# A change to a kernel

A Trainium2 kernel in Tile. Each change is traced through the code before it is run; then its result is given, and at the end why.

## The inputs

From the reference program:

~~~python
kernel_name = 'mk_adj_resnorm_d2_adj_64_6da680'
def setup_inputs(seed: int = 0):
    np.random.seed(seed)
    _w = jnp.asarray
    def _rec_inputs():
        import jax
        import jax.numpy as jnp
        _gk = jax.random.key(seed)
        x = -9.806e-05 + 1 * jax.random.normal(jax.random.fold_in(_gk, 1), (4096, 64), jnp.float32)
        _a = jax.random.bernoulli(jax.random.fold_in(_gk, 2), 0.00390625, (4096, 4096))
        _af = _a.astype(jnp.float32)
        adj = _af
        return x, adj
    x, adj = _rec_inputs()
    def _L0_gnn_setup():
        import jax, jax.numpy as jnp
        import numpy as np
        N, D_IN, D_OUT = (8192, 64, 64)
        MAX_NEIGH = 100
        DECAY = 0.5
        key = jax.random.key(seed)
        k1, k2, k3, k4 = jax.random.split(key, 4)
        stdv = 1.0 / np.sqrt(D_OUT)
        inputs = {'input': jax.random.normal(k1, (N, D_IN), dtype=jnp.float32), 'adj': jax.random.randint(k2, (N, N), 0, 2).astype(jnp.float32), 'weight': jax.random.uniform(k3, (D_IN, D_OUT), minval=-stdv, maxval=stdv, dtype=jnp.float32), 'bias': jax.random.uniform(k4, (D_OUT,), minval=-stdv, maxval=stdv, dtype=jnp.float32)}
        return inputs
    _L0_gnn_all = _L0_gnn_setup()
    _L0_gnn_in = {k: v for k, v in _L0_gnn_all.items() if k in ('weight', 'bias', )}
    del _L0_gnn_all
    def _L1_gnn_setup():
        import jax, jax.numpy as jnp
        import numpy as np
        N, D_IN, D_OUT = (16384, 64, 64)
        AVG_DEG = 32.0
        L2_EPS = 1e-12
        key = jax.random.key(seed)
        kx, ka, kw, kb = jax.random.split(key, 4)
        X = jax.random.normal(kx, (N, D_IN), dtype=jnp.float32)
        adj = (jax.random.uniform(ka, (N, N)) < AVG_DEG / N).astype(jnp.float32)
        bound = 1.0 / np.sqrt(2 * D_IN)
        W = jax.random.uniform(kw, (2 * D_IN, D_OUT), dtype=jnp.float32, minval=-bound, maxval=bound)
        b = jax.random.uniform(kb, (D_OUT,), dtype=jnp.float32, minval=-bound, maxval=bound)
        return {'X': X, 'adj': adj, 'W': W, 'b': b}
    _L1_gnn_all = _L1_gnn_setup()
    _L1_gnn_in = {k: v for k, v in _L1_gnn_all.items() if k in ('W', 'b', )}
    del _L1_gnn_all
    return {
        "x": x,
        "adj": adj,
        "L0_gnn_weight": _L0_gnn_in["weight"],
        "L0_gnn_bias": _L0_gnn_in["bias"],
        "L1_gnn_W": _L1_gnn_in["W"],
        "L1_gnn_b": _L1_gnn_in["b"],
    }
~~~

## The kernel

This version passes the check below.

~~~python
from collections import defaultdict
from contextlib import ExitStack
import concourse.bass as bass
import concourse.tile as tile
from concourse import mybir
from concourse.bass import ts
from concourse._compat import with_exitstack
F32 = mybir.dt.float32
BF16 = mybir.dt.bfloat16
FP16 = mybir.dt.float16
F8 = mybir.dt.float8e4
I16 = mybir.dt.int16
I32 = mybir.dt.int32
AF = mybir.ActivationFunctionType
ALU = mybir.AluOpType
AX = mybir.AxisListType
PE = mybir.EngineType.PE
ACT = mybir.EngineType.Activation
DVE = mybir.EngineType.DVE
POOL = mybir.EngineType.Pool
SP = mybir.EngineType.SP
P = 128
R = 512
TB = R // P
KB = 4
H = P // 2
MAX_NEIGH = 100
STEP = 128.0
W_EXP = 127 - MAX_NEIGH
LO = 2048.0
LN_EPS = 1e-5
L2_EPS = 1e-12
QUOTA = 4
KEPT = 4
@with_exitstack
def adj_resnorm_kernel(
    ctx: ExitStack,
    tc: tile.TileContext,
    x: bass.AP,
    x_pairs: bass.AP,
    adjT: bass.AP,
    w0: bass.AP,
    b0: bass.AP,
    w1: bass.AP,
    b1: bass.AP,
    out: bass.AP,
):
    nc = tc.nc
    D = w0.shape[0]
    NG, NK = adjT.shape[0], adjT.shape[1]
    NB = NK * KB
    NH = 2 * NB
    NS = NG * NK
    PSUM = bass.MemoryType.PSUM
    const = ctx.enter_context(tc.tile_pool(name="const", bufs=1))
    a16p = ctx.enter_context(tc.tile_pool(name="a16", bufs=23))
    a8p = ctx.enter_context(tc.tile_pool(name="a8", bufs=KEPT * (NK - KEPT)))
    wp = ctx.enter_context(tc.tile_pool(name="wp", bufs=2))
    epi = ctx.enter_context(tc.tile_pool(name="epi", bufs=2))
    one = ctx.enter_context(tc.tile_pool(name="one", bufs=3))
    small = ctx.enter_context(tc.tile_pool(name="small", bufs=2))
    ps_v = ctx.enter_context(tc.tile_pool(name="ps_v", bufs=2, space=PSUM))
    ps_a = ctx.enter_context(tc.tile_pool(name="ps_a", bufs=1, space=PSUM))
    ps_m = ctx.enter_context(tc.tile_pool(name="ps_m", bufs=2, space=PSUM))
    ctx.enter_context(tc.manual_schedule(engines={PE, ACT, DVE, POOL, SP}))
    chunks = []
    for g in range(NG):
        n = 1 if g == 0 else 2 if g < 4 else 4
        chunks += [[(g, k) for k in range(k0, k0 - n, -1)] for k0 in range(NK - 1, -1, -n)]
    steps = [s for c in chunks for s in c]
    when = {s: i for i, s in enumerate(steps)}
    A = [[None] * NK for _ in range(NG)]
    loads = iter(steps)
    def load_next(n=1, pieces=1):
        for _ in range(n):
            s = next(loads, None)
            if s is None:
                return
            g, k = s
            a = a16p.tile([P, KB, R], BF16, tag="a16", name=f"a16_{g}_{k}")
            for h in range(pieces):
                qs = slice(h * KB // pieces, (h + 1) * KB // pieces)
                nc.gpsimd.dma_start(out=a[:, qs, :], in_=adjT[g, k][:, qs, :])
            A[g][k] = a
    x1 = const.tile([P, NB, D], F32, name="x1")
    xhl = const.tile([P, NB, 2 * D], FP16, name="xhl")
    x1hl = const.tile([P, NB, 2 * D], FP16, name="x1hl")
    c1 = const.tile([P, NB, D], F32, name="c1")
    xp = c1
    def load_xp(k):
        nc.gpsimd.dma_start(out=xp[:, ts(k, KB), :], in_=x_pairs[:, ts(k, KB), :])
    def load_x(g):
        nc.gpsimd.dma_start(out=x1[:, ts(g, TB), :], in_=x[:, ts(g, TB), :])
    load_next(1, pieces=2)
    dist = epi.tile([P, P], I32, tag="hT", name="dist")
    nc.gpsimd.iota(dist, [[1, P]], base=0, channel_multiplier=-1)
    load_next()
    of_p = epi.tile([P, P], I32, tag="y", name="of_p")
    nc.gpsimd.iota(of_p, [[2, KB], [2 * KB, 16], [1, 2]], base=0, channel_multiplier=-1)
    of_m = epi.tile([P, P], I32, tag="z", name="of_m")
    nc.gpsimd.iota(of_m, [[4, 2], [1, 2], [2 * KB, 16], [2, 2]], base=0, channel_multiplier=-1)
    load_xp(NK - 1)
    for k in range(NK - 2, 2, -1):
        load_next()
        load_xp(k)
    idle = epi.tile([P, R], BF16, tag="near", name="idle")
    nc.vector.memset(idle, 0.0)
    PW = 2 * NK - 2
    pick = const.tile([P, PW + 32], BF16, name="pick")
    nc.vector.memset(pick, 0.0)
    nc.vector.memset(pick[0:H, PW : PW + 1], 1.0)
    nc.vector.memset(pick[H:P, PW + 1 : PW + 2], 1.0)
    ones = const.tile([P, 1], BF16, name="ones")
    nc.vector.memset(ones, 1.0)
    zero = const.tile([P, 1], F32, name="zero")
    nc.vector.memset(zero, 0.0)
    eps_ln = const.tile([P, 1], F32, name="eps_ln")
    nc.vector.memset(eps_ln, LN_EPS)
    ident = const.tile([P, P], F32, name="ident")
    nc.vector.tensor_scalar(ident, dist, 0.0, None, ALU.is_equal)
    has = epi.tile([P, P], BF16, tag="sq", name="has")
    nc.vector.tensor_scalar(has, of_p, 0.0, None, ALU.is_equal)
    past = epi.tile([P, P], BF16, tag="hT", name="past")
    nc.vector.tensor_scalar(past, of_m, 0.0, None, ALU.is_lt)
    mine = const.tile([P, 2 * NK, H], BF16, name="mine")
    for q in range(KB):
        rows = slice(q * 32, (q + 1) * 32)
        one_hot = ident[rows, q * 32 : q * 32 + 2 * NK].unsqueeze(2).to_broadcast([32, 2 * NK, H])
        if q % 2:
            nc.scalar.mul(mine[rows], one_hot, STEP)
        else:
            nc.vector.tensor_scalar(mine[rows], one_hot, STEP, None, ALU.mult)
    tri = const.tile([P, H], BF16, name="tri")
    for c in range(2):
        rows = slice(c * H, (c + 1) * H)
        nc.vector.tensor_scalar(tri[rows], dist[rows, rows], 0.0, -STEP, ALU.is_lt, ALU.mult)
        nc.vector.scalar_tensor_tensor(
            tri[rows], ident[rows, rows], STEP * MAX_NEIGH, tri[rows], ALU.mult, ALU.add
        )
    most = const.tile([P, 1], F32, name="most")
    nc.vector.memset(most, MAX_NEIGH)
    less = const.tile([P, 1], F32, name="less")
    nc.vector.memset(less, -STEP * MAX_NEIGH)
    w0_sb = const.tile([P, D], F32, name="w0_sb")
    wn_sb = const.tile([P, D], F32, name="wn_sb")
    w1_sb = const.tile([D + 1, 2 * D], F32, name="w1_sb")
    b0_sb = const.tile([P, D], F32, name="b0_sb")
    part = {}
    deg = const.tile([P, NB], F32, name="deg")
    least = const.tile([P, NB], F32, name="least")
    power = const.tile([P, 2 * TB], F32, name="power")
    nc.vector.memset(power, -0.5)
    x1T = const.tile([D + 1, R], F32, name="x1T")
    nc.vector.memset(x1T[D : D + 1, :], 1.0)
    def load_weights():
        nc.sync.dma_start(out=w0_sb[0:D, :], in_=w0)
        nc.sync.dma_start(out=w0_sb[D:P, :], in_=w0)
        nc.sync.dma_start(out=b0_sb, in_=b0.partition_broadcast(P))
        nc.sync.dma_start(out=w1_sb[0:D, 0:D], in_=w1[0:D, :])
        nc.sync.dma_start(out=w1_sb[0:D, D : 2 * D], in_=w1[D : 2 * D, :])
        nc.sync.dma_start(out=w1_sb[D : D + 1, 0:D], in_=b1[None, :])
        nc.sync.dma_start(out=wn_sb[0:D, :], in_=w1[D : 2 * D, :])
        nc.sync.dma_start(out=wn_sb[D:P, :], in_=w1[D : 2 * D, :])
    xrs = {}
    def split_x(k):
        bs = ts(k, KB)
        nc.scalar.copy(xhl[:, bs, 0:D], xp[:, bs, :])
        xrs[k] = epi.tile([P, KB, D], F32, tag="z", name=f"xr_{k}")
        nc.gpsimd.tensor_tensor(xrs[k], xp[:, bs, :], xhl[:, bs, 0:D], ALU.subtract)
    def split_x_low(k):
        nc.vector.tensor_scalar(xhl[:, ts(k, KB), D : 2 * D], xrs[k], LO, None, ALU.mult)
    def prepare():
        nc.vector.tensor_scalar(w0_sb[0:D, :], w0_sb[0:D, :], 2.0**W_EXP, None, ALU.mult)
        nc.vector.tensor_scalar(w0_sb[D:P, :], w0_sb[D:P, :], 2.0**W_EXP / LO, None, ALU.mult)
        nc.vector.memset(w1_sb[D : D + 1, D : 2 * D], 0.0)
    def prepare_last():
        nc.vector.tensor_scalar(wn_sb[D:P, :], wn_sb[D:P, :], 1.0 / LO, None, ALU.mult)
    def add_b0(g):
        xs = x1[:, ts(g, TB), :]
        nc.gpsimd.tensor_tensor(xs, xs, b0_sb.unsqueeze(1).to_broadcast([P, TB, D]), ALU.add)
    cnt = {}
    cs = {}
    near = {}
    def count(g, k, first, last):
        if first:
            cnt[g] = ps_m.tile([P, R], F32, tag="m", name=f"cnt_{g}_{k}")
        for q in range(KB):
            nc.tensor.matmul(
                cnt[g][q * 32 : (q + 1) * 32, :],
                lhsT=pick[:, PW - 2 * k : PW - 2 * k + 32],
                rhs=A[g][k][:, q, :],
                start=first,
                stop=last,
            )
        if last:
            new = one.tile([P, R], BF16, tag="cs", name=f"cs_{g}_{k}")
            if g in cs:
                nc.vector.tensor_tensor(new, cnt[g], cs[g], ALU.add)
            else:
                nc.vector.tensor_copy(new, cnt[g])
            cs[g] = new
    def spread(g, k):
        pr = ps_m.tile([P, R], F32, tag="m", name=f"rep_{g}_{k}")
        nc.tensor.matmul(pr, lhsT=further, rhs=cs[g], start=True, stop=True)
        near[g] = epi.tile([P, R], BF16, tag="near", name=f"near_{g}_{k}")
        nc.scalar.activation(near[g], pr, AF.Relu, bias=most, scale=-1.0)
    halves = [slice(0, H), slice(H, P)]
    def weigh(g, k, nr):
        w = wp.tile([P, KB, R], I16, tag="w", name=f"w_{g}_{k}")
        v = [ps_v.tile([P, 2, R], F32, tag="v", name=f"v_{g}_{k}_{i}") for i in range(2)]
        for i in range(2):
            for r in range(2):
                for c in range(2):
                    nc.tensor.matmul(
                        v[i][halves[c], r, :],
                        lhsT=tri[halves[r], :],
                        rhs=A[g][k][halves[r], 2 * i + c, :],
                        start=True,
                        stop=False,
                    )
        for i in range(2):
            for r in range(2):
                rows = slice((2 * i + r) * 32, (2 * i + r + 1) * 32)
                nc.tensor.matmul(
                    v[i][:, r, :],
                    lhsT=mine[rows, 2 * k : 2 * k + 2, :],
                    rhs=nr[rows, :],
                    start=False,
                    stop=True,
                )
        nc.scalar.activation(w[:, 0:2, :], v[0], AF.Relu, bias=less)
        nc.vector.tensor_scalar(w[:, 2:4, :], v[1], -STEP * MAX_NEIGH, 0.0, ALU.add, ALU.max)
        return w
    acc0 = {}
    def gather(g, k, w):
        if k == NK - 1:
            acc0[g] = ps_a.tile([P, R], F32, tag="acc0", name=f"acc0_{g}")
        for q in range(KB):
            b = k * KB + q
            nc.tensor.matmul(
                acc0[g],
                lhsT=xhl[:, b, :],
                rhs=w[:, q, :].bitcast(BF16),
                start=(k, q) == (NK - 1, 0),
                stop=(k, q) == (0, KB - 1),
            )
    def second(acc, g, b, first, last):
        nc.tensor.matmul(acc, lhsT=x1hl[:, b, :], rhs=A[g][b // KB][:, b % KB, :], start=first, stop=last)
    to_keep = [(g, k, h) for g in range(KEPT) for k in range(NK - 1, KEPT - 1, -1) for h in range(2)]
    kept = {}
    def keep_next():
        if not to_keep:
            return
        g, k, h = to_keep.pop(0)
        if h == 0:
            kept[g, k] = a8p.tile([P, KB, R], F8, tag="a8", name=f"a8_{g}_{k}")
        qs = slice(h * KB // 2, (h + 1) * KB // 2)
        nc.scalar.copy(kept[g, k][:, qs, :], A[g][k][:, qs, :], saturate=False)
        if h == 1:
            A[g][k] = kept[g, k]
    jobs = [(0, 0, 2), (1, 0, 2), (2, 0, 2), (3, 0, 3), (2, 2, 4), (0, 2, 4), (1, 2, 4)]
    jobs += [(4, 0, 4), (5, 0, 5), (6, 0, 3)]
    have = {g: 0 for g in range(NG)}
    acc1 = {}
    todo = [(g, b, b == k0 * KB, b == k1 * KB - 1) for g, k0, k1 in jobs for b in range(k0 * KB, k1 * KB)]
    def ready(i, g, b):
        k = b // KB
        return i >= NK * (k + 1) + 6 and i >= when[g, k]
    def evict_part(g):
        acc = acc1.pop(g)
        if g in part:
            nc.vector.tensor_tensor(part[g], acc, part[g], ALU.add)
        else:
            part[g] = const.tile([P, R], F32, name=f"part_{g}")
            nc.vector.tensor_copy(part[g], acc)
    def some_sums(i, n):
        done = None
        while n and todo and done is None and ready(i, todo[0][0], todo[0][1]):
            g, b, first, last = todo.pop(0)
            if first:
                acc1[g] = ps_a.tile([P, R], F32, tag="acc1", name=f"acc_part_{g}_{b}")
            second(acc1[g], g, b, first, last)
            have[g] = b // KB + 1
            n -= 1
            if last:
                done = g
        return done
    ep = {}
    def root_a(v, eps, name):
        s = small.tile([P, v.shape[1]], F32, tag="s", name=f"s_{name}")
        nc.scalar.activation(s, v, AF.Sqrt, bias=eps)
        return s
    def root_b(s, v, eps, name):
        q = small.tile([P, v.shape[1]], F32, tag="q", name=f"q_{name}")
        nc.vector.tensor_tensor(q, s, s, ALU.mult)
        nc.vector.scalar_tensor_tensor(q, q, eps, v, ALU.add, ALU.add)
        r = small.tile([P, v.shape[1]], F32, tag="r", name=f"r_{name}")
        nc.vector.reciprocal(q, q)
        nc.vector.scalar_tensor_tensor(r, s, 2.0, q, ALU.mult, ALU.mult)
        return r
    def root_p(v, eps, name, tag):
        n = v.shape[1]
        r = small.tile([P, n], F32, tag=tag, name=f"{tag}_{name}")
        if eps:
            nc.gpsimd.tensor_scalar(r, v, eps, None, ALU.add)
            v = r
        nc.gpsimd.tensor_tensor(r, v, power[:, 0:n], ALU.pow)
        return r
    def moments(y, name):
        n = y.shape[1]
        st = small.tile([P, n, 6], F32, tag="st", name=f"st_{name}")
        mv = small.tile([P, n, 2], F32, tag="mv", name=f"mv_{name}")
        for t in range(n):
            nc.vector.bn_stats(st[:, t, :], y[:, t, :])
        for t in range(n):
            nc.vector.bn_aggr(mv[:, t, :], st[:, t, :])
        return mv
    def first_hT(g):
        ep["hT", g] = epi.tile([P, R], F32, tag="hT", name=f"hT0_{g}")
        nc.scalar.copy(ep["hT", g], acc0[g])
    def first_pz(g):
        pz = ep["pz", g] = ps_m.tile([P, TB, D + 1], F32, tag="m", name=f"pz0_{g}")
        for t in range(TB):
            nc.tensor.matmul(pz[:, t, 0:D], lhsT=ep["hT", g][:, ts(t, P)], rhs=w0_sb, start=True, stop=True)
        for t in range(TB):
            nc.tensor.matmul(pz[:, t, D : D + 1], lhsT=cs[g][:, ts(t, P)], rhs=ones, start=True, stop=True)
    def first_y(g):
        pz = ep["pz", g]
        y = ep["y", g] = epi.tile([P, TB, D], F32, tag="y", name=f"y0_{g}")
        nc.vector.tensor_tensor(y, pz[:, :, 0:D], x1[:, ts(g, TB), :], ALU.add)
        nc.vector.tensor_scalar(deg[:, ts(g, TB)], pz[:, :, D], 1.0, 1.0, ALU.add, ALU.max)
    def first_mv(g):
        ep["mv", g] = moments(ep["y", g], f"l0_{g}")
    def first_least(g):
        m = least[:, ts(g, TB)]
        nc.vector.tensor_scalar(m, deg[:, ts(g, TB)], L2_EPS, None, ALU.mult)
        nc.vector.tensor_tensor(m, m, m, ALU.mult)
    def first_s(g):
        ep["s", g] = root_a(ep["mv", g][:, :, 1], eps_ln, f"l0_{g}")
    def first_r(g):
        ep["r", g] = root_b(ep["s", g], ep["mv", g][:, :, 1], eps_ln, f"l0_{g}")
    def first_x1(g):
        mv, y, r = ep["mv", g], ep["y", g], ep["r", g]
        for t in range(TB):
            nc.vector.tensor_scalar(
                x1[:, g * TB + t, :], y[:, t, :], mv[:, t, 0:1], r[:, t : t + 1], ALU.subtract, ALU.mult
            )
    def first_hi(g):
        nc.scalar.copy(x1hl[:, ts(g, TB), 0:D], x1[:, ts(g, TB), :])
    def first_xl(g):
        xl = ep["xl", g] = epi.tile([P, TB, D], F32, tag="z", name=f"xl_{g}")
        nc.vector.tensor_tensor(xl, x1[:, ts(g, TB), :], x1hl[:, ts(g, TB), 0:D], ALU.subtract)
    def first_lo(g):
        nc.scalar.mul(x1hl[:, ts(g, TB), D : 2 * D], ep["xl", g], LO)
    def first_px(g):
        px = ep["px", g] = ps_m.tile([D, R], F32, tag="m", name=f"px_{g}")
        for t in range(TB):
            nc.tensor.transpose(px[:, ts(t, P)], x1[:, g * TB + t, :], ident)
    def first_x1T(g):
        nc.scalar.copy(x1T[0:D, :], ep["px", g])
    def first_pu(g):
        pu = ep["pu", g] = ps_m.tile([P, TB, 2 * D], F32, tag="m", name=f"pu_{g}")
        for t in range(TB):
            nc.tensor.matmul(pu[:, t, :], lhsT=x1T[:, ts(t, P)], rhs=w1_sb, start=True, stop=True)
    def first_c1(g):
        pu = ep["pu", g]
        t1 = epi.tile([P, TB, D], F32, tag="sq", name=f"t1_{g}")
        nc.vector.tensor_tensor(t1, pu[:, :, 0:D], deg[:, ts(g, TB)].unsqueeze(2).to_broadcast([P, TB, D]), ALU.mult)
        nc.vector.tensor_tensor(c1[:, ts(g, TB), :], pu[:, :, D : 2 * D], t1, ALU.add)
    hooks = defaultdict(list)
    def at(i, engine, fn, *args):
        hooks[i, engine].append((fn, args))
    def run(i, engine):
        for fn, args in hooks.pop((i, engine), []):
            fn(*args)
    for k in range(NK):
        i = when[0, k]
        at(i, POOL, split_x, k)
        at(i, DVE, split_x_low, k)
    at(NK - 2, DVE, prepare)
    at(2 * NK + 2, DVE, prepare_last)
    for g in range(NG):
        at(NK * g + 3, POOL, load_x, g)
        at(NK * g + 7, POOL, add_b0, g)
    for g in range(NG - 1):
        i = NK * (g + 1)
        at(i + 1, ACT, first_hT, g)
        at(i + 1, PE, first_pz, g)
        at(i + 2, DVE, first_y, g)
        at(i + 2, DVE, first_mv, g)
        at(i + 3, "ACT, late", first_s, g)
        at(i + 4, DVE, first_r, g)
        at(i + 4, DVE, first_x1, g)
        at(i + 5, ACT, first_hi, g)
        at(i + 5, DVE, first_xl, g)
        at(i + 5, PE, first_px, g)
        at(i + 6, ACT, first_lo, g)
        at(i + 6, ACT, first_x1T, g)
        at(i + 6, PE, first_pu, g)
        at(i + 6, DVE, first_least, g)
        at(i + 8, DVE, first_c1, g)
    pi = ps_m.tile([P, R], F32, tag="m", name="pi")
    for i in range(12):
        nc.tensor.matmul(pi, lhsT=idle[:, 0:P], rhs=idle, start=True, stop=True)
    pf = ps_m.tile([P, P], F32, tag="m", name="pf")
    nc.tensor.matmul(pf, lhsT=has[0:NH, :], rhs=past[0:NH, :], start=True, stop=True)
    further = const.tile([P, P], BF16, name="further")
    nc.vector.tensor_copy(further, pf)
    count(0, NK - 1, True, True)
    nc.vector.memset(w0_sb, 0.0)
    load_weights()
    spread(0, NK - 1)
    held = None
    for c, chunk in enumerate(chunks):
        ahead = chunks[c + 1] if c + 1 < len(chunks) else []
        n, m = len(chunk), len(ahead)
        shares = [ahead[i * m // n : (i + 1) * m // n] for i in range(n)]
        for i in range(0, n - 1, 2):
            shares[i : i + 2] = [shares[i] + shares[i + 1], []]
        nr = near[chunk[0][0]]
        for (g, k), share in zip(chunk, shares):
            i = when[g, k]
            run(i, ACT)
            run(i, POOL)
            load_next()
            if i < 3:
                load_xp(2 - i)
            w = weigh(g, k, nr) if i == 0 else None
            for s in share:
                count(*s, s == ahead[0], s == ahead[-1])
            w = w or weigh(g, k, nr)
            run(i, "ACT, late")
            done = some_sums(i, QUOTA)
            if share and share[-1] == ahead[-1]:
                spread(*ahead[-1])
            if i >= NK:
                keep_next()
            if held is not None:
                gather(*held)
            held = (g, k, w)
            run(i, PE)
            run(i, DVE)
            if done is not None:
                evict_part(done)
    assert not todo
    L = NG - 1
    acc = {}
    a_half, b_half = slice(0, R // 2), slice(R // 2, R)
    def own(g, b0, b1):
        for b in range(b0, b1):
            second(acc[g], g, b, b == have[g] * KB, b == NB - 1)
    def own_half(rows, b0, b1):
        for b in range(b0, b1):
            nc.tensor.matmul(
                acc[L, rows.start],
                lhsT=x1hl[:, b, :],
                rhs=A[L][b // KB][:, b % KB, rows],
                start=b == 0,
                stop=b == NB - 1,
            )
    def last_hT(g):
        ep["hT", g] = epi.tile([P, R], F32, tag="hT", name=f"hT1_{g}")
        if g in part:
            nc.vector.tensor_tensor(ep["hT", g], acc[g], part[g], ALU.add)
        else:
            nc.scalar.copy(ep["hT", g], acc[g])
    def half_hT(rows):
        if rows.start == 0:
            ep["hT", L] = epi.tile([P, R], F32, tag="hT", name=f"hT1_{L}")
        nc.scalar.copy(ep["hT", L][:, rows], acc[L, rows.start])
    def unit(*slabs):
        return "_".join(map(str, slabs)), [g * TB + t for g in slabs for t in range(TB)]
    def half_unit(h):
        return f"{L}{'ab'[h]}", [L * TB + 2 * h, L * TB + 2 * h + 1]
    def spans(bs):
        for t in range(0, len(bs), TB):
            n = min(TB, len(bs) - t)
            yield slice(t, t + n), slice(bs[t], bs[t] + n)
    def last_pz(u):
        name, bs = u
        pz = ep["pz1", name] = ps_m.tile([P, len(bs), D], F32, tag="m", name=f"pz1_{name}")
        for t, b in enumerate(bs):
            h = ep["hT", b // TB]
            nc.tensor.matmul(pz[:, t, :], lhsT=h[:, ts(b % TB, P)], rhs=wn_sb, start=True, stop=True)
    def last_z(u):
        name, bs = u
        z = ep["z", name] = epi.tile([P, len(bs), D], F32, tag="z", name=f"z_{name}")
        for t, c in spans(bs):
            nc.vector.tensor_tensor(z[:, t, :], ep["pz1", name][:, t, :], c1[:, c, :], ALU.add)
    def last_sq(u, on_act):
        name, bs = u
        z = ep["z", name]
        sq = ep["sq", name] = epi.tile([P, len(bs), D], F32, tag="sq", name=f"sq_{name}")
        if on_act:
            nc.scalar.activation(sq, z, AF.Relu)
            nc.scalar.activation(sq, sq, AF.Square)
        else:
            nc.vector.scalar_tensor_tensor(sq, z, 0.0, z, ALU.max, ALU.mult)
    def last_ss(u):
        name, bs = u
        ss = ep["ss", name] = small.tile([P, len(bs)], F32, tag="ss", name=f"ss_{name}")
        nc.vector.tensor_reduce(ss, ep["sq", name], AX.X, ALU.add)
        for t, c in spans(bs):
            nc.vector.tensor_tensor(ss[:, t], ss[:, t], least[:, c], ALU.max)
    def last_rn(u, on_pool):
        name, bs = u
        ss = ep["ss", name]
        if on_pool:
            ep["rn", name] = root_p(ss, None, name, "rn")
        else:
            ep["rn", name] = root_b(root_a(ss, zero, f"n_{name}"), ss, zero, f"n_{name}")
    def last_y(u, on_pool):
        name, bs = u
        n = len(bs)
        y = ep["y1", name] = epi.tile([P, n, D], F32, tag="y", name=f"y1_{name}")
        rn = ep["rn", name].unsqueeze(2).to_broadcast([P, n, D])
        nc.vector.scalar_tensor_tensor(y, ep["z", name], 0.0, rn, ALU.max, ALU.mult)
        engine = nc.gpsimd if on_pool else nc.vector
        for t, c in spans(bs):
            engine.tensor_tensor(y[:, t, :], y[:, t, :], x1[:, c, :], ALU.add)
    def last_mv(u):
        name, bs = u
        ep["mv1", name] = moments(ep["y1", name], f"l1_{name}")
    def last_r(u, on_pool):
        name, bs = u
        mv = ep["mv1", name]
        if not on_pool:
            s1 = root_a(mv[:, :, 1], eps_ln, f"l1_{name}")
            ep["r1", name] = root_b(s1, mv[:, :, 1], eps_ln, f"l1_{name}")
            return
        r = ep["r1", name] = root_p(mv[:, :, 1], LN_EPS, name, "r1")
        off = ep["off", name] = small.tile([P, len(bs)], F32, tag="off", name=f"off_{name}")
        nc.gpsimd.tensor_tensor(off, mv[:, :, 0], r, ALU.mult)
        nc.gpsimd.tensor_scalar(off, off, -1.0, None, ALU.mult)
    def last_o(u, on_act):
        name, bs = u
        y, mv, r = ep["y1", name], ep["mv1", name], ep["r1", name]
        o = wp.tile([P, len(bs), D], F32, tag="w", name=f"o_{name}")
        for t in range(len(bs)):
            if on_act:
                off = ep["off", name]
                nc.scalar.activation(
                    o[:, t, :], y[:, t, :], AF.Identity, bias=off[:, t : t + 1], scale=r[:, t : t + 1]
                )
            else:
                nc.vector.tensor_scalar(
                    o[:, t, :], y[:, t, :], mv[:, t, 0:1], r[:, t : t + 1], ALU.subtract, ALU.mult
                )
        for t, c in spans(bs):
            g, c0 = divmod(c.start, TB)
            nc.sync.dma_start(out=out[g][:, c0 : c0 + c.stop - c.start, :], in_=o[:, t, :])
    gather(*held)
    run(NS, DVE)
    first_hT(L)
    va = ps_v.tile([P, 2, R], F32, tag="v", name="va")
    vb = ps_v.tile([P, 2, R], F32, tag="v", name="vb")
    def acc_of(g, tag, rows=R, name=None):
        return ps_a.tile([P, rows], F32, tag=tag, name=f"acc_right_{name or g}")
    acc.update({5: va[:, 0, :], 2: vb[:, 0, :], 1: va[:, 1, :], 4: vb[:, 1, :]})
    acc[0] = acc_of(0, "acc1")
    last = L * KB
    own(5, 20, 24)
    first_pz(L)
    first_y(L)
    first_mv(L)
    first_s(L)
    first_r(L)
    first_x1(L)
    first_hi(L)
    first_xl(L)
    first_lo(L)
    first_least(L)
    own(5, 24, last)
    own(2, 16, last)
    first_px(L)
    first_x1T(L)
    own(0, 16, 24)
    own(5, last, NB)
    last_hT(5)
    own(2, last, NB)
    last_hT(2)
    first_pu(L)
    first_c1(L)
    u = unit(5, 2)
    last_pz(u)
    own(0, 24, NB)
    last_z(u)
    last_sq(u, True)
    last_hT(0)
    last_ss(u)
    last_rn(u, True)
    own(1, 16, NB)
    last_hT(1)
    last_y(u, True)
    own(4, 16, 24)
    v = unit(0, 1)
    last_pz(v)
    own(4, 24, NB)
    last_mv(u)
    last_r(u, True)
    last_z(v)
    last_sq(v, True)
    last_hT(4)
    last_ss(v)
    last_rn(v, True)
    last_o(u, True)
    acc[3] = acc_of(3, "acc0")
    own(3, 12, NB)
    last_y(v, True)
    last_hT(3)
    acc[6] = acc_of(6, "acc1")
    own(6, 12, 20)
    u = unit(4, 3)
    last_pz(u)
    last_mv(v)
    last_r(v, True)
    last_z(u)
    last_sq(u, True)
    last_o(v, True)
    own(6, 20, NB)
    last_ss(u)
    last_rn(u, True)
    last_hT(6)
    acc[L, 0] = acc_of(L, "acc0", R // 2, "7a")
    own_half(a_half, 0, NB // 4)
    v = unit(6)
    last_pz(v)
    own_half(a_half, NB // 4, NB)
    last_z(v)
    last_sq(v, False)
    last_y(u, True)
    last_ss(v)
    last_rn(v, True)
    half_hT(a_half)
    acc[L, R // 2] = acc_of(L, "acc1", R // 2, "7b")
    own_half(b_half, 0, NB // 2)
    last_y(v, False)
    last_mv(u)
    last_r(u, True)
    last_o(u, True)
    u, w = half_unit(0), half_unit(1)
    last_pz(u)
    own_half(b_half, NB // 2, NB)
    last_mv(v)
    last_r(v, True)
    last_z(u)
    last_sq(u, False)
    last_ss(u)
    last_rn(u, True)
    half_hT(b_half)
    last_pz(w)
    last_o(v, True)
    last_y(u, False)
    last_z(w)
    last_sq(w, False)
    last_ss(w)
    last_mv(u)
    last_r(u, True)
    last_rn(w, False)
    last_y(w, False)
    last_o(u, True)
    last_mv(w)
    last_r(w, False)
    last_o(w, False)
_INS = ["x", "x_pairs", "adjT", "L0_gnn_weight", "L0_gnn_bias", "L1_gnn_W", "L1_gnn_b"]
def kernel(**inputs):
    import numpy as np
    import concourse.bacc as bacc
    from concourse.bass_utils import run_bass_kernel_spmd
    n, d = inputs["x"].shape
    arrays = dict(inputs)
    a = np.asarray(arrays.pop("adj")).reshape(n // R, R, n // (KB * P), KB, P)
    arrays["adjT"] = a.transpose(0, 2, 4, 3, 1)
    v = np.asarray(inputs["x"])
    arrays["x"] = v.reshape(n // P, P, d).transpose(1, 0, 2)
    v = v.reshape(n // (2 * P), 2, 2, P // 2, d)
    arrays["x_pairs"] = v.transpose(1, 3, 0, 2, 4).reshape(P, n // P, d)
    nc = bacc.Bacc("TRN2", target_bir_lowering=False, num_devices=1)
    sent, args = {}, []
    for name in _INS:
        v = np.ascontiguousarray(arrays[name])
        sent[f"in_{name}_dram"] = v
        args.append(nc.dram_tensor(f"in_{name}_dram", v.shape, mybir.dt.from_np(v.dtype), kind="ExternalInput").ap())
    args.append(nc.dram_tensor("out_0_dram", (n // R, P, TB, d), F32, kind="ExternalOutput").ap())
    with tile.TileContext(nc) as tc:
        adj_resnorm_kernel(tc, *args)
    r = run_bass_kernel_spmd(nc, [sent], core_ids=[0])
    o = r.results[0]["out_0_dram"]
    return np.ascontiguousarray(o.transpose(0, 2, 1, 3)).reshape(n, d)
~~~

## The check

Each version is built for the chip and then run in the instruction-level simulator with its race detector on. The run must end, and the outputs must be finite and agree with the reference within bounds. A version can fail by a data race, a semaphore race, a deadlock, NaN or inf, wrong values, a read of memory that it has not written, or a refusal by the build. The simulator fills memory that was never written with NaN and refuses most reads of bytes that still belong to an earlier tile. Tile gives a tile its slot at its first write; tiles of one tag take their slots in the order in which the code first writes them, while other ready work may be reordered; a deadlock over slots is found when the kernel is built.

## Change 1, to the kernel above

~~~diff
--- before.py
+++ after.py
@@ -65,8 +65,11 @@
     ctx.enter_context(tc.manual_schedule(engines={PE, ACT, DVE, POOL, SP}))
     chunks = []
     for g in range(NG):
-        n = 1 if g == 0 else 2 if g < 4 else 4
-        chunks += [[(g, k) for k in range(k0, k0 - n, -1)] for k0 in range(NK - 1, -1, -n)]
+        sizes = {0: [1] * 8, 1: [1] * 4 + [2] * 2, 2: [2] * 4, 3: [2] * 4}.get(g, [4] * 2)
+        k = NK
+        for n in sizes:
+            chunks.append([(g, k - 1 - i) for i in range(n)])
+            k -= n
     steps = [s for c in chunks for s in c]
     when = {s: i for i, s in enumerate(steps)}
     A = [[None] * NK for _ in range(NG)]
@@ -122,6 +125,7 @@
     nc.vector.tensor_scalar(has, of_p, 0.0, None, ALU.is_equal)
     past = epi.tile([P, P], BF16, tag="hT", name="past")
     nc.vector.tensor_scalar(past, of_m, 0.0, None, ALU.is_lt)
+    nc.scalar.activation(zero, zero, AF.Sqrt)
     mine = const.tile([P, 2 * NK, H], BF16, name="mine")
     for q in range(KB):
         rows = slice(q * 32, (q + 1) * 32)
@@ -143,22 +147,28 @@
     nc.vector.memset(less, -STEP * MAX_NEIGH)
     w0_sb = const.tile([P, D], F32, name="w0_sb")
     wn_sb = const.tile([P, D], F32, name="wn_sb")
-    w1_sb = const.tile([D + 1, 2 * D], F32, name="w1_sb")
+    w1_sb = const.tile([P, 2 * D], F32, name="w1_sb")
+    w1_parts = const.tile([P, 3, 2 * D], BF16, name="w1_parts")
+    b1_parts = const.tile([P, TB, D], BF16, name="b1_parts")
+    nc.vector.memset(b1_parts, 0.0)
     b0_sb = const.tile([P, D], F32, name="b0_sb")
+    b1_sb = epi.tile([P, D], F32, tag="y", name="b1_sb")
     part = {}
     deg = const.tile([P, NB], F32, name="deg")
     least = const.tile([P, NB], F32, name="least")
     power = const.tile([P, 2 * TB], F32, name="power")
     nc.vector.memset(power, -0.5)
-    x1T = const.tile([D + 1, R], F32, name="x1T")
-    nc.vector.memset(x1T[D : D + 1, :], 1.0)
+    x1T = const.tile([P, R], FP16, name="x1T")
+    ident16 = const.tile([P, P], FP16, name="ident16")
+    nc.vector.tensor_copy(ident16, ident)
     def load_weights():
         nc.sync.dma_start(out=w0_sb[0:D, :], in_=w0)
         nc.sync.dma_start(out=w0_sb[D:P, :], in_=w0)
         nc.sync.dma_start(out=b0_sb, in_=b0.partition_broadcast(P))
-        nc.sync.dma_start(out=w1_sb[0:D, 0:D], in_=w1[0:D, :])
-        nc.sync.dma_start(out=w1_sb[0:D, D : 2 * D], in_=w1[D : 2 * D, :])
-        nc.sync.dma_start(out=w1_sb[D : D + 1, 0:D], in_=b1[None, :])
+        for h in range(2):
+            for c in range(2):
+                nc.sync.dma_start(out=w1_sb[h * D : (h + 1) * D, c * D : (c + 1) * D], in_=w1[c * D : (c + 1) * D, :])
+        nc.sync.dma_start(out=b1_sb, in_=b1.partition_broadcast(P))
         nc.sync.dma_start(out=wn_sb[0:D, :], in_=w1[D : 2 * D, :])
         nc.sync.dma_start(out=wn_sb[D:P, :], in_=w1[D : 2 * D, :])
     xrs = {}
@@ -172,9 +182,22 @@
     def prepare():
         nc.vector.tensor_scalar(w0_sb[0:D, :], w0_sb[0:D, :], 2.0**W_EXP, None, ALU.mult)
         nc.vector.tensor_scalar(w0_sb[D:P, :], w0_sb[D:P, :], 2.0**W_EXP / LO, None, ALU.mult)
-        nc.vector.memset(w1_sb[D : D + 1, D : 2 * D], 0.0)
     def prepare_last():
         nc.vector.tensor_scalar(wn_sb[D:P, :], wn_sb[D:P, :], 1.0 / LO, None, ALU.mult)
+        nc.vector.tensor_scalar(w1_sb[D:P, :], w1_sb[D:P, :], 1.0 / LO, None, ALU.mult)
+        for j in range(3):
+            nc.vector.tensor_copy(w1_parts[:, j, :], w1_sb)
+            if j < 2:
+                nc.vector.tensor_tensor(w1_sb, w1_sb, w1_parts[:, j, :], ALU.subtract)
+    def prepare_b1():
+        for j in range(3):
+            nc.vector.tensor_copy(
+                b1_parts[j * 32 : j * 32 + 1], b1_sb[j * 32 : j * 32 + 1].unsqueeze(1).to_broadcast([1, TB, D])
+            )
+            if j < 2:
+                high = epi.tile([P, D], BF16, tag="sq", name=f"b1_high_{j}")
+                nc.vector.tensor_copy(high, b1_sb)
+                nc.vector.tensor_tensor(b1_sb, b1_sb, high, ALU.subtract)
     def add_b0(g):
         xs = x1[:, ts(g, TB), :]
         nc.gpsimd.tensor_tensor(xs, xs, b0_sb.unsqueeze(1).to_broadcast([P, TB, D]), ALU.add)
@@ -248,14 +271,17 @@
         nc.tensor.matmul(acc, lhsT=x1hl[:, b, :], rhs=A[g][b // KB][:, b % KB, :], start=first, stop=last)
     to_keep = [(g, k, h) for g in range(KEPT) for k in range(NK - 1, KEPT - 1, -1) for h in range(2)]
     kept = {}
-    def keep_next():
+    def keep_next(i):
         if not to_keep:
             return
         g, k, h = to_keep.pop(0)
         if h == 0:
             kept[g, k] = a8p.tile([P, KB, R], F8, tag="a8", name=f"a8_{g}_{k}")
         qs = slice(h * KB // 2, (h + 1) * KB // 2)
-        nc.scalar.copy(kept[g, k][:, qs, :], A[g][k][:, qs, :], saturate=False)
+        if i % 4 == 3:
+            nc.vector.tensor_copy(kept[g, k][:, qs, :], A[g][k][:, qs, :], saturate=False)
+        else:
+            nc.scalar.copy(kept[g, k][:, qs, :], A[g][k][:, qs, :], saturate=False)
         if h == 1:
             A[g][k] = kept[g, k]
     jobs = [(0, 0, 2), (1, 0, 2), (2, 0, 2), (3, 0, 3), (2, 2, 4), (0, 2, 4), (1, 2, 4)]
@@ -265,7 +291,7 @@
     todo = [(g, b, b == k0 * KB, b == k1 * KB - 1) for g, k0, k1 in jobs for b in range(k0 * KB, k1 * KB)]
     def ready(i, g, b):
         k = b // KB
-        return i >= NK * (k + 1) + 6 and i >= when[g, k]
+        return i >= NK * (k + 1) + 7 and i >= when[g, k]
     def evict_part(g):
         acc = acc1.pop(g)
         if g in part:
@@ -306,10 +332,11 @@
             v = r
         nc.gpsimd.tensor_tensor(r, v, power[:, 0:n], ALU.pow)
         return r
-    def moments(y, name):
+    def moments(y, name, mv=None):
         n = y.shape[1]
         st = small.tile([P, n, 6], F32, tag="st", name=f"st_{name}")
-        mv = small.tile([P, n, 2], F32, tag="mv", name=f"mv_{name}")
+        if mv is None:
+            mv = small.tile([P, n, 2], F32, tag="mv", name=f"mv_{name}")
         for t in range(n):
             nc.vector.bn_stats(st[:, t, :], y[:, t, :])
         for t in range(n):
@@ -353,15 +380,19 @@
     def first_lo(g):
         nc.scalar.mul(x1hl[:, ts(g, TB), D : 2 * D], ep["xl", g], LO)
     def first_px(g):
-        px = ep["px", g] = ps_m.tile([D, R], F32, tag="m", name=f"px_{g}")
+        px = ep["px", g] = ps_m.tile([P, R], FP16, tag="m", name=f"px_{g}")
         for t in range(TB):
-            nc.tensor.transpose(px[:, ts(t, P)], x1[:, g * TB + t, :], ident)
+            nc.tensor.transpose(px[:, ts(t, P)], x1hl[:, g * TB + t, :], ident16)
     def first_x1T(g):
-        nc.scalar.copy(x1T[0:D, :], ep["px", g])
+        nc.scalar.copy(x1T, ep["px", g])
     def first_pu(g):
         pu = ep["pu", g] = ps_m.tile([P, TB, 2 * D], F32, tag="m", name=f"pu_{g}")
         for t in range(TB):
-            nc.tensor.matmul(pu[:, t, :], lhsT=x1T[:, ts(t, P)], rhs=w1_sb, start=True, stop=True)
+            for j in range(3):
+                nc.tensor.matmul(
+                    pu[:, t, :], lhsT=x1T[:, ts(t, P)], rhs=w1_parts[:, j, :], start=(t, j) == (0, 0), stop=False
+                )
+        nc.tensor.matmul(pu[:, :, 0:D], lhsT=ones.to_broadcast([P, P]), rhs=b1_parts, start=False, stop=True)
     def first_c1(g):
         pu = ep["pu", g]
         t1 = epi.tile([P, TB, D], F32, tag="sq", name=f"t1_{g}")
@@ -378,13 +409,13 @@
         at(i, POOL, split_x, k)
         at(i, DVE, split_x_low, k)
     at(NK - 2, DVE, prepare)
-    at(2 * NK + 2, DVE, prepare_last)
+    at(NK - 1, DVE, prepare_last)
+    at(NK, DVE, prepare_b1)
     for g in range(NG):
         at(NK * g + 3, POOL, load_x, g)
         at(NK * g + 7, POOL, add_b0, g)
     for g in range(NG - 1):
         i = NK * (g + 1)
-        at(i + 1, ACT, first_hT, g)
         at(i + 1, PE, first_pz, g)
         at(i + 2, DVE, first_y, g)
         at(i + 2, DVE, first_mv, g)
@@ -393,10 +424,10 @@
         at(i + 4, DVE, first_x1, g)
         at(i + 5, ACT, first_hi, g)
         at(i + 5, DVE, first_xl, g)
-        at(i + 5, PE, first_px, g)
         at(i + 6, ACT, first_lo, g)
-        at(i + 6, ACT, first_x1T, g)
-        at(i + 6, PE, first_pu, g)
+        at(i + 6, PE, first_px, g)
+        at(i + 7, ACT, first_x1T, g)
+        at(i + 7, PE, first_pu, g)
         at(i + 6, DVE, first_least, g)
         at(i + 8, DVE, first_c1, g)
     pi = ps_m.tile([P, R], F32, tag="m", name="pi")
@@ -433,11 +464,13 @@
             done = some_sums(i, QUOTA)
             if share and share[-1] == ahead[-1]:
                 spread(*ahead[-1])
-            if i >= NK:
-                keep_next()
+            if i > NK and i % NK:
+                keep_next(i)
             if held is not None:
                 gather(*held)
             held = (g, k, w)
+            if g > 0 and k == NK - 1:
+                first_hT(g - 1)
             run(i, PE)
             run(i, DVE)
             if done is not None:
@@ -509,36 +542,49 @@
             ep["rn", name] = root_p(ss, None, name, "rn")
         else:
             ep["rn", name] = root_b(root_a(ss, zero, f"n_{name}"), ss, zero, f"n_{name}")
-    def last_y(u, on_pool):
+    def last_y(u, on_pool, y=None):
         name, bs = u
         n = len(bs)
-        y = ep["y1", name] = epi.tile([P, n, D], F32, tag="y", name=f"y1_{name}")
+        if y is None:
+            y = epi.tile([P, n, D], F32, tag="y", name=f"y1_{name}")
+        ep["y1", name] = y
         rn = ep["rn", name].unsqueeze(2).to_broadcast([P, n, D])
         nc.vector.scalar_tensor_tensor(y, ep["z", name], 0.0, rn, ALU.max, ALU.mult)
         engine = nc.gpsimd if on_pool else nc.vector
         for t, c in spans(bs):
             engine.tensor_tensor(y[:, t, :], y[:, t, :], x1[:, c, :], ALU.add)
-    def last_mv(u):
-        name, bs = u
-        ep["mv1", name] = moments(ep["y1", name], f"l1_{name}")
+    def last_mv(u, mv=None):
+        name, bs = u
+        ep["mv1", name] = moments(ep["y1", name], f"l1_{name}", mv)
+    def last_s(u):
+        name, bs = u
+        ep["s1", name] = root_a(ep["mv1", name][:, :, 1], eps_ln, f"l1_{name}")
+    def offset(u, engine):
+        name, bs = u
+        mv, r = ep["mv1", name], ep["r1", name]
+        off = ep["off", name] = small.tile([P, len(bs)], F32, tag="off", name=f"off_{name}")
+        if engine is nc.vector:
+            engine.scalar_tensor_tensor(off, mv[:, :, 0], -1.0, r, ALU.mult, ALU.mult)
+        else:
+            engine.tensor_tensor(off, mv[:, :, 0], r, ALU.mult)
+            engine.tensor_scalar(off, off, -1.0, None, ALU.mult)
     def last_r(u, on_pool):
         name, bs = u
-        mv = ep["mv1", name]
-        if not on_pool:
-            s1 = root_a(mv[:, :, 1], eps_ln, f"l1_{name}")
-            ep["r1", name] = root_b(s1, mv[:, :, 1], eps_ln, f"l1_{name}")
-            return
-        r = ep["r1", name] = root_p(mv[:, :, 1], LN_EPS, name, "r1")
-        off = ep["off", name] = small.tile([P, len(bs)], F32, tag="off", name=f"off_{name}")
-        nc.gpsimd.tensor_tensor(off, mv[:, :, 0], r, ALU.mult)
-        nc.gpsimd.tensor_scalar(off, off, -1.0, None, ALU.mult)
-    def last_o(u, on_act):
-        name, bs = u
-        y, mv, r = ep["y1", name], ep["mv1", name], ep["r1", name]
-        o = wp.tile([P, len(bs), D], F32, tag="w", name=f"o_{name}")
-        for t in range(len(bs)):
+        v = ep["mv1", name][:, :, 1]
+        if on_pool:
+            ep["r1", name] = root_p(v, LN_EPS, name, "r1")
+            offset(u, nc.gpsimd)
+        else:
+            ep["r1", name] = root_b(ep["s1", name], v, eps_ln, f"l1_{name}")
+            offset(u, nc.vector)
+    def last_o(u, t0, t1, on_act=True):
+        name, bs = u
+        y, mv, r, off = ep["y1", name], ep["mv1", name], ep["r1", name], ep["off", name]
+        if t0 == 0:
+            ep["o", name] = wp.tile([P, len(bs), D], F32, tag="w", name=f"o_{name}")
+        o = ep["o", name]
+        for t in range(t0, t1):
             if on_act:
-                off = ep["off", name]
                 nc.scalar.activation(
                     o[:, t, :], y[:, t, :], AF.Identity, bias=off[:, t : t + 1], scale=r[:, t : t + 1]
                 )
@@ -546,9 +592,11 @@
                 nc.vector.tensor_scalar(
                     o[:, t, :], y[:, t, :], mv[:, t, 0:1], r[:, t : t + 1], ALU.subtract, ALU.mult
                 )
+    def store(u):
+        name, bs = u
         for t, c in spans(bs):
             g, c0 = divmod(c.start, TB)
-            nc.sync.dma_start(out=out[g][:, c0 : c0 + c.stop - c.start, :], in_=o[:, t, :])
+            nc.sync.dma_start(out=out[g][:, c0 : c0 + c.stop - c.start, :], in_=ep["o", name][:, t, :])
     gather(*held)
     run(NS, DVE)
     first_hT(L)
@@ -572,9 +620,10 @@
     first_least(L)
     own(5, 24, last)
     own(2, 16, last)
+    own(0, 16, 20)
     first_px(L)
     first_x1T(L)
-    own(0, 16, 24)
+    own(0, 20, 24)
     own(5, last, NB)
     last_hT(5)
     own(2, last, NB)
@@ -603,7 +652,8 @@
     last_hT(4)
     last_ss(v)
     last_rn(v, True)
-    last_o(u, True)
+    last_o(u, 0, 8)
+    store(u)
     acc[3] = acc_of(3, "acc0")
     own(3, 12, NB)
     last_y(v, True)
@@ -616,7 +666,8 @@
     last_r(v, True)
     last_z(u)
     last_sq(u, True)
-    last_o(v, True)
+    last_o(v, 0, 8)
+    store(v)
     own(6, 20, NB)
     last_ss(u)
     last_rn(u, True)
@@ -626,42 +677,51 @@
     v = unit(6)
     last_pz(v)
     own_half(a_half, NB // 4, NB)
+    last_y(u, True)
     last_z(v)
     last_sq(v, False)
-    last_y(u, True)
     last_ss(v)
     last_rn(v, True)
     half_hT(a_half)
     acc[L, R // 2] = acc_of(L, "acc1", R // 2, "7b")
     own_half(b_half, 0, NB // 2)
-    last_y(v, False)
     last_mv(u)
-    last_r(u, True)
-    last_o(u, True)
-    u, w = half_unit(0), half_unit(1)
-    last_pz(u)
+    last_s(u)
+    last_y(v, True)
+    wa, wb = half_unit(0), half_unit(1)
+    w = unit(L)
+    last_pz(wa)
     own_half(b_half, NB // 2, NB)
+    last_r(u, False)
+    last_o(u, 0, 2)
+    last_z(wa)
+    last_sq(wa, False)
+    last_ss(wa)
+    last_rn(wa, True)
+    half_hT(b_half)
+    last_pz(wb)
+    last_o(u, 2, 6)
     last_mv(v)
     last_r(v, True)
-    last_z(u)
-    last_sq(u, False)
-    last_ss(u)
-    last_rn(u, True)
-    half_hT(b_half)
-    last_pz(w)
-    last_o(v, True)
-    last_y(u, False)
-    last_z(w)
-    last_sq(w, False)
-    last_ss(w)
-    last_mv(u)
-    last_r(u, True)
-    last_rn(w, False)
-    last_y(w, False)
-    last_o(u, True)
-    last_mv(w)
+    y = ep["y1", w[0]] = epi.tile([P, TB, D], F32, tag="near", name="y1_7")
+    mv = ep["mv1", w[0]] = small.tile([P, TB, 2], F32, tag="mv", name="mv_7")
+    last_y(wa, True, y[:, 0:2, :])
+    last_z(wb)
+    last_sq(wb, False)
+    last_ss(wb)
+    last_mv(wa, mv[:, 0:2, :])
+    last_rn(wb, False)
+    last_o(u, 6, 8)
+    store(u)
+    last_o(v, 0, 4)
+    store(v)
+    last_y(wb, False, y[:, 2:4, :])
+    last_mv(wb, mv[:, 2:4, :])
+    last_s(w)
     last_r(w, False)
-    last_o(w, False)
+    last_o(w, 0, 2)
+    last_o(w, 2, 4, on_act=False)
+    store(w)
 _INS = ["x", "x_pairs", "adjT", "L0_gnn_weight", "L0_gnn_bias", "L1_gnn_W", "L1_gnn_b"]
 def kernel(**inputs):
     import numpy as np
~~~

### Trace

1. Hunks in order.
- `sizes`: slab 1 becomes four chunks of one and two of two.
- `activation(zero, zero, AF.Sqrt)`: one added ACT write.
- Constants: `w1_sb` [P,128]; new `w1_parts`, `b1_parts`, `ident16`; `b1_sb` in epi tag "y"; `x1T` fp16 [P,R]. Their loads and `prepare_last`/`prepare_b1` follow.
- `keep_next(i)`: some copies go to DVE; multiples of 8 are skipped.
- `ready`: +7 in place of +6.
- `first_px/x1T/pu`: fp16 transpose, three bf16 products, a bias product.
- `first_hT` moves behind `gather`; hooks shift by one step.
- Tail: split `last_o`, `store`, `last_s`, `offset`, shared `y1_7` and `mv_7`.

2. Does `zero` stay zero? Its memset precedes the Sqrt in the code, and x' = 0 takes a special result, finite 0 for sqrt. Closed.

3. SBUF space, per partition in bytes. Const: four 8192 tiles 32768, pick 96, five scalars 160, ident 512, mine 2048, tri 128, w0/wn/b0 768, w1_sb 512, w1_parts 768, b1_parts 512, deg+least 256, power 32, x1T 1024, ident16 256, further 256, seven parts 14336: 54432. a16 23·4096 = 94208; a8 16·2048 = 32768; wp 8192; epi 2·(2048·4+1024) = 18432; one 3072; small 2·480 = 960. Sum 212064. The Trainium skill's SBUF page gives about 208 KiB usable, 212992. It fits with under 1,000 bytes over.

4. PSUM: v takes 4 banks, acc0 and acc1 2, m 2. `px` fp16 is 1 KiB in one bank, so the total stays 8.

5. Weights. The double loop `w1_sb[h*D:(h+1)*D, c*D:(c+1)*D]` fills all 128 rows and columns. At step 7 rows D:P are scaled by 1/LO, then split into three bf16 parts, about 24 bits. `x1T` holds hi in rows 0..63 and LO·lo in 64..127, as `x1hl` has it, so the product is (hi+lo)·W. Values agree.

6. Bias. `b1_parts` is zeroed; rows 0, 32 and 64 receive high, residue and second residue. `b1_sb` is reduced on all partitions between copies, so row 32 reads its own residue. Ones of [P,P] sum the three rows into every output row. The target `pu[:, :, 0:D]` matches the old placement of b1. The copies keep their partition on both sides, at legal starts 0/32/64.

7. PSUM bits in `first_pu`. `start` is set only at (t,j)=(0,0), clearing the whole bank. For t=1, j=0 finds the bits clear and overwrites; j=1,2 add. The bias product finds all bits set and adds. This is the idiom of one `first_mm` per bank in the skill's PSUM page. Columns D:2D never get `stop` in a product of their own; that page says `last_mm` has no observable effect on hardware.

8. Transpose: input `x1hl[:, b, :]` is [128,128] fp16, identity fp16, output fp16, unit step and even count, so each pair fills an aligned word. ACT reads 2-byte PSUM legally. Order: `first_lo` is issued at i+6 on ACT, `first_px` follows in that step's PE hook, copy at i+7 ACT, `pu` at i+7 PE. Tile tracks these dependences.

9. Slots of "cs" (3) in the new singles. Step 6 writes cs0's last, step 7 cs1a, step 8 cs1b, step 9 cs1c, and `first_pz(0)` reads cs0's last at the end of step 9. Does cs1c wait for it? That would be a cycle, since PE's `spread` at step 9 needs cs1c before `pz`. But cs1a's readers, `spread` at 7 and the add at 8, are already past, so a slot is free. Slots need not rotate: in the passing code tile 28 of a16 could never take tile 5's slot in time. Live tiles are cs0, cs1b, cs1c: exactly three. The question closes on the free pool.

10. Tag "m" (2). Step 9: cnt, rep, then pz. Step 10: cnt takes rep's slot; rep takes cnt's after the DVE copy, or pz's after `first_y`. DVE's work before `first_y` needs only earlier PE work. Step 14: cnt, rep, px; step 15: pu; step 16: cnt in px's slot, rep in cnt's or pu's. In slab 4, step 32 cnt, step 33 pz, step 34 rep after cnt is copied. No cycle appears.

11. a16 with slower keeping. Step i loads tile 6+i, so i−16 releases are needed before step i+1's counts. Keep calls by step 22: 13, giving 6, plus (0,0) from step 15: 7 against 6. Step 24: 7 kept plus (0,0),(0,1),(1,0): 10 against 8. Step 32: 10+8 = 18 against 16. Step 38: 27 calls give 13, plus 10: 23 against 22. Step 44: 16+16 = 32 against 28. Step 54: 40 against 38. Step 57, the last load: 43 against 41. The supply suffices throughout, and no tile is kept before its weigh: (3,7), step 24, is kept from 36.

12. Does `todo` empty with +7? Quota 4 drains one k a step: (2,3) at 39, (4,0) at 44, (5,0) at 48, (6,0) at 55, (6,2) at 57. `assert not todo` holds.

13. Moved `first_hT(g-1)`: at step NK·g, `held` is (g−1,0), and its gather carries `stop`, issued just before. `acc0[g]` is first written one step later. The hT copy precedes `first_pz` at i+1. Nothing else waits on the removed hook.

14. DVE keep: `tensor_copy` bf16 to fp8 in SBUF of 0/1 values is exact. `saturate=False` on the vector builder appears in no other line; the Trainium skill does not say whether it is accepted.

15. "y" slots: of_p and b1_sb precede y0_0 (step 10) and y0_1 (18); b1_sb's last reader runs at step 8. "sq" gives `high` twice, both short-lived.

16. Tail names. `w = unit(L)` is named "7", wa "7a", wb "7b". `y1_7` halves come from `last_y(wa)` and `last_y(wb)`, mv halves likewise; `last_s(w)` reads both after. `ep["s1"]` for u is set before `last_r(u, False)`; `off` exists for u, v and w before `last_o`. u covers 0–2, 2–6, 6–8; v 0–4; w 0–2 and 2–4, each then stored.

17. Tail slots: third z (7a) needs z_4_3, last read by the earlier `last_y(u)`; z_7b needs z_6, read by `last_y(v)`. o_7 waits for `store(u)`. off_7 and the third r need `last_o(u,6,8)`, issued earlier on ACT. mv_7 needs mv_4_3, finished at `last_r(u)`. All wait on earlier work.

18. Weighing: no fault was found. Riskiest are the cs slots at step 9, closed by cs1a's early release, and the bias add into `pu`, closed by `start=(t, j) == (0, 0)`. The remaining doubts are the unseen `saturate` keyword and the space margin of under 1,000 bytes. The forecast is a pass.

Verdict before the run: it passes the check (chance of passing: 80 in 100).

### Result

The version passed the check. It also gave the right result on a Trainium2 chip.

## Why change 1 passed

A near version deadlocked:

~~~text
DeadlockException: Deadlock detected!
Tile y1_7_3329 (needed by I-3331, InstTensorScalarPtr from kernel.py::552) is waiting for a slot of tag 'y' of pool 'epi' (bufs=2); all of that tag's slots are held by y1_4_3_3211, y1_6_3263.
If the tiles on a line above must be live at the same time, raise bufs= for their tag or give some of them another tag.
  line 745, in kernel: with tile.TileContext(nc) as tc:
~~~

From that version to this one:

~~~diff
--- before.py
+++ after.py
@@ -388,10 +388,10 @@
     def first_pu(g):
         pu = ep["pu", g] = ps_m.tile([P, TB, 2 * D], F32, tag="m", name=f"pu_{g}")
-        nc.tensor.matmul(pu[:, :, 0:D], lhsT=ones.to_broadcast([P, P]), rhs=b1_parts, start=True, stop=False)
         for t in range(TB):
             for j in range(3):
                 nc.tensor.matmul(
-                    pu[:, t, :], lhsT=x1T[:, ts(t, P)], rhs=w1_parts[:, j, :], start=False, stop=(t, j) == (TB - 1, 2)
+                    pu[:, t, :], lhsT=x1T[:, ts(t, P)], rhs=w1_parts[:, j, :], start=(t, j) == (0, 0), stop=False
                 )
+        nc.tensor.matmul(pu[:, :, 0:D], lhsT=ones.to_broadcast([P, P]), rhs=b1_parts, start=False, stop=True)
     def first_c1(g):
         pu = ep["pu", g]
@@ -704,5 +704,5 @@
     last_mv(v)
     last_r(v, True)
-    y = ep["y1", w[0]] = epi.tile([P, TB, D], F32, tag="y", name="y1_7")
+    y = ep["y1", w[0]] = epi.tile([P, TB, D], F32, tag="near", name="y1_7")
     mv = ep["mv1", w[0]] = small.tile([P, TB, 2], F32, tag="mv", name="mv_7")
     last_y(wa, True, y[:, 0:2, :])
~~~

The likeliest place to break is `y1_7`, whose second half is written late, in the crowded end. Its line is `epi.tile([P, TB, D], F32, tag="near", name="y1_7")`. Tag "near" has two slots. Its earlier tiles, `idle` and the `near_…` tiles, are read only by PE matmuls, for `idle` before the main loop and for the `near_…` tiles in it. The first write of `y1_7`, in `last_y(wa, True, y[:, 0:2, :])`, therefore waits only on finished work. At 4·64·4 = 1024 bytes it also fits that tag's 512·2.

The near version used tag "y" there, and the message shows both slots held by `y1_4_3` and `y1_6`. The code makes a cycle of it. The DVE write of `y1_7` needs `y1_4_3` freed, which takes `last_o(u, 6, 8)` on ACT. ACT is given the square root of `last_rn(wb, False)` before that. That root needs `last_ss(wb)`, which DVE is given after the write of `y1_7`. Waiting for `y1_6` is no better, since `last_o(v, 0, 4)` comes later still on ACT. The rule, from the message and the kernel's `manual_schedule`: a tile's first write must not need a slot whose last reader is queued behind work depending on that write. The chain beyond the named tiles is read from the code.

The trace in hindsight. The forecast was right. The sums recount: 212064 bytes against about 208 KiB leaves under 1,000, and the a16 releases at steps 22, 38 and 57 are 7, 23 and 43 against needs of 6, 22 and 41.

The gap is step 17, which goes through z, o, off, r and mv but never the slot of `y1_7`; step 16 treats only its names and halves. Step 18 ranked the cs slots and the bias add as riskiest, not this tile. Step 14 left open whether the vector copy takes `saturate=False`; the passing build settles that. The pass also settles the space margin. Step 9 rested on free slots not rotating, which it inferred from the passing a16 pattern.

To carry over. When a tail of a manually scheduled kernel is split and reordered, take each new tile's tag, list the tiles holding its slots, and check that their last readers are not queued behind work that needs the new tile's first write.
